# Dispatch phase: PSUM evacuation of every step shared between ScalarE and VectorE, with new semaphore counts and fewer filler matmuls

A Trainium2 kernel in raw Bass, reviewed for correctness before it was run.

## The reference

~~~python
import numpy as np
import jax
import jax.numpy as jnp
def _softmax(x, axis=-1):
    return jax.nn.softmax(x, axis=axis)
def _gelu(x):
    return jax.nn.gelu(x, approximate=True)
def _silu(x):
    return jax.nn.silu(x)
def _sigmoid(x):
    return jax.nn.sigmoid(x)
def _layernorm(x, axis=-1, eps=1e-05):
    m = jnp.mean(x, axis=axis, keepdims=True)
    v = jnp.var(x, axis=axis, keepdims=True)
    return (x - m) / jnp.sqrt(v + eps)
def _scatter_add(tgt, idx, src, axis=0):
    return tgt.at[idx].add(src)
def _segment_sum(src, seg, n):
    return jax.ops.segment_sum(src, seg, n)
kernel_name = 'mk_decoder_postln_d1_seqx_r4_4069ca'
def setup_inputs(seed: int=0):
    np.random.seed(seed)
    _w = jnp.asarray
    def _rec_inputs():
        import jax
        import jax.numpy as jnp
        _rk = jax.random.key(seed)
        x = -0.0002928 + 1 * jax.random.normal(jax.random.fold_in(_rk, 1), (16, 256, 256), jnp.float32)
        _lenS = 256 - jax.random.randint(jax.random.fold_in(_rk, 7), (16,), 0, max(1, 256 // 4) + 1, jnp.int32)
        _lenS2 = 256 - jax.random.randint(jax.random.fold_in(_rk, 8), (16,), 0, max(1, 256 // 4) + 1, jnp.int32)
        _ctx_1024P = jax.random.normal(jax.random.fold_in(_rk, 11), (16, 16, 256), jnp.float32)
        _ctx_1024c = jax.random.dirichlet(jax.random.fold_in(_rk, 511), 0.3 * jnp.ones((16,), jnp.float32), (16, 256))
        _ctx_1024t = jnp.einsum('bsk,bkd->bsd', _ctx_1024c, _ctx_1024P)
        _ctx_1024t = _ctx_1024t * jax.lax.rsqrt(jnp.mean(jnp.square(_ctx_1024t)) + 1e-12) * 0.953939
        ctx_1024 = 2.81802e-05 + 1.00001 * (_ctx_1024t + 0.3 * jax.random.normal(jax.random.fold_in(_rk, 611), (16, 256, 256), jnp.float32))
        _validS = jnp.arange(256)[None, :] < _lenS[:, None]
        _validS2 = jnp.arange(256)[None, :] < _lenS2[:, None]
        _causal = jnp.tril(jnp.ones((256, 256), dtype=bool))
        mask_BxS2_bk1 = jnp.broadcast_to(_validS2[:, :], (16, 256))
        return (x, ctx_1024, mask_BxS2_bk1)
    x, ctx_1024, mask_BxS2_bk1 = _rec_inputs()
    def _L0_attn_setup():
        import jax, jax.numpy as jnp
        import numpy as np
        import math
        B_, S_, D_, R_, NC_, NK_, SD_, KK_ = (4, 512, 256, 128, 64, 8192, 64, 8)
        def _reference_tuple_inner(x, A, Bm, W_imp, W_router, compress, K, V):
            B, S, D = x.shape
            kk = KK_
            xB = jnp.einsum('bsd,de->sbe', x, Bm)
            def step(h, u):
                h = h @ A + u
                return (h, None)
            h0 = jnp.zeros((B, A.shape[0]), x.dtype)
            h_final, _ = jax.lax.scan(step, h0, xB)
            h_proj = h_final @ W_imp.T
            importance = jax.nn.softmax(jnp.einsum('bsd,bd->bs', x, h_proj), axis=-1)
            token_pref = jax.nn.softmax(jnp.einsum('bsd,nd->bsn', x, W_router), axis=-1)
            neuron_w = jnp.einsum('bs,bsn->bn', importance, token_pref)
            neuron_w = neuron_w / (neuron_w.sum(-1, keepdims=True) + 1e-08)
            shared_compress = jnp.einsum('bn,ndr->bdr', neuron_w, compress)
            Q = jnp.einsum('bsd,bdr->bsr', x, shared_compress)
            scores = jnp.einsum('bsr,nr->bsn', Q, K) / math.sqrt(K.shape[1])
            topk_scores, topk_idx = jax.lax.top_k(scores, kk)
            weights = jax.nn.softmax(topk_scores, axis=-1)
            selected_V = V[topk_idx]
            output = jnp.einsum('bskd,bsk->bsd', selected_V, weights)
            return (output, importance, neuron_w, topk_idx, weights)
        key = jax.random.key(seed)
        ks = jax.random.split(key, 8)
        return {'x': jax.random.normal(ks[0], (B_, S_, D_), jnp.float32), 'A': jax.random.normal(ks[1], (SD_, SD_), jnp.float32) * 0.01, 'Bm': jax.random.normal(ks[2], (D_, SD_), jnp.float32) * 0.01, 'W_imp': jax.random.normal(ks[3], (D_, SD_), jnp.float32) * 0.02, 'W_router': jax.random.normal(ks[4], (NC_, D_), jnp.float32) * 0.02, 'compress': jax.random.normal(ks[5], (NC_, D_, R_), jnp.float32) * (1.0 / math.sqrt(D_)), 'K': jax.random.normal(ks[6], (NK_, R_), jnp.float32) * 0.02, 'V': jax.random.normal(ks[7], (NK_, D_), jnp.float32) * 0.02}
    _L0_attn_all = _L0_attn_setup()
    _L0_attn_in = {k: v for k, v in _L0_attn_all.items() if k in ('A', 'Bm', 'W_imp', 'W_router', 'compress', 'K', 'V')}
    del _L0_attn_all
    def _L0_xattn_setup():
        import jax, jax.numpy as jnp
        import numpy as np
        B, N, M = (4, 256, 1024)
        DQ, DC = (256, 256)
        H, DH = (16, 64)
        INNER = H * DH
        SCALE = DH ** (-0.5)
        key = jax.random.key(seed)
        ks = jax.random.split(key, 6)
        x = jax.random.normal(ks[0], (B, N, DQ), dtype=jnp.float32)
        context = jax.random.normal(ks[1], (B, M, DC), dtype=jnp.float32)
        mask = jax.random.bernoulli(ks[2], 0.9, (B, M))
        Wq = jax.random.normal(ks[3], (DQ, INNER), dtype=jnp.float32) / np.sqrt(DQ)
        Wkv = jax.random.normal(ks[4], (DC, 2 * INNER), dtype=jnp.float32) / np.sqrt(DC)
        Wo = jax.random.normal(ks[5], (INNER, DQ), dtype=jnp.float32) / np.sqrt(INNER)
        bo = jnp.zeros((DQ,), dtype=jnp.float32)
        return {'x': x, 'context': context, 'mask': mask, 'Wq': Wq, 'Wkv': Wkv, 'Wo': Wo, 'bo': bo}
    _L0_xattn_all = _L0_xattn_setup()
    _L0_xattn_in = {k: v for k, v in _L0_xattn_all.items() if k in ('Wq', 'Wkv', 'Wo', 'bo')}
    del _L0_xattn_all
    def _L0_ffn_setup():
        import jax, jax.numpy as jnp
        import numpy as np
        DM = 256
        NEXPERTS = 32
        EXPERTSETS = 4
        EXPERTSIZE = 32
        BATCH, SEQ = (4, 512)
        key = jax.random.key(seed)
        k0, k1, k2, k3 = jax.random.split(key, 4)
        scale = 0.02
        x = jax.random.normal(k0, (BATCH, SEQ, DM), jnp.float32)
        controller = jax.random.normal(k1, (DM, NEXPERTS, EXPERTSETS), jnp.float32) * scale
        f1 = jax.random.normal(k2, (DM, NEXPERTS, EXPERTSETS, EXPERTSIZE), jnp.float32) * scale
        bias = jnp.zeros((NEXPERTS, EXPERTSETS, EXPERTSIZE), jnp.float32)
        f2 = jax.random.normal(k3, (NEXPERTS, EXPERTSETS, EXPERTSIZE, DM), jnp.float32) * scale
        return {'x': x, 'controller': controller, 'f1': f1, 'bias': bias, 'f2': f2}
    _L0_ffn_all = _L0_ffn_setup()
    _L0_ffn_in = {k: v for k, v in _L0_ffn_all.items() if k in ('controller', 'f1', 'bias', 'f2')}
    del _L0_ffn_all
    return {'x': x, 'ctx_1024': ctx_1024, 'mask_BxS2_bk1': mask_BxS2_bk1, 'L0_attn_A': _L0_attn_in['A'], 'L0_attn_Bm': _L0_attn_in['Bm'], 'L0_attn_W_imp': _L0_attn_in['W_imp'], 'L0_attn_W_router': _L0_attn_in['W_router'], 'L0_attn_compress': _L0_attn_in['compress'], 'L0_attn_K': _L0_attn_in['K'], 'L0_attn_V': _L0_attn_in['V'], 'L0_xattn_Wq': _L0_xattn_in['Wq'], 'L0_xattn_Wkv': _L0_xattn_in['Wkv'], 'L0_xattn_Wo': _L0_xattn_in['Wo'], 'L0_xattn_bo': _L0_xattn_in['bo'], 'L0_ffn_controller': _L0_ffn_in['controller'], 'L0_ffn_f1': _L0_ffn_in['f1'], 'L0_ffn_bias': _L0_ffn_in['bias'], 'L0_ffn_f2': _L0_ffn_in['f2']}
def reference(x, ctx_1024, mask_BxS2_bk1, L0_attn_A, L0_attn_Bm, L0_attn_W_imp, L0_attn_W_router, L0_attn_compress, L0_attn_K, L0_attn_V, L0_xattn_Wq, L0_xattn_Wkv, L0_xattn_Wo, L0_xattn_bo, L0_ffn_controller, L0_ffn_f1, L0_ffn_bias, L0_ffn_f2):
    import jax
    import jax.numpy as jnp
    def _L0_attn_ref(x, A, Bm, W_imp, W_router, compress, K, V):
        import jax, jax.numpy as jnp
        import numpy as np
        import math
        B_, S_, D_, R_, NC_, NK_, SD_, KK_ = (4, 512, 256, 128, 64, 8192, 64, 8)
        def _reference_tuple_inner(x, A, Bm, W_imp, W_router, compress, K, V):
            B, S, D = x.shape
            kk = KK_
            xB = jnp.einsum('bsd,de->sbe', x, Bm)
            def step(h, u):
                h = h @ A + u
                return (h, None)
            h0 = jnp.zeros((B, A.shape[0]), x.dtype)
            h_final, _ = jax.lax.scan(step, h0, xB)
            h_proj = h_final @ W_imp.T
            importance = jax.nn.softmax(jnp.einsum('bsd,bd->bs', x, h_proj), axis=-1)
            token_pref = jax.nn.softmax(jnp.einsum('bsd,nd->bsn', x, W_router), axis=-1)
            neuron_w = jnp.einsum('bs,bsn->bn', importance, token_pref)
            neuron_w = neuron_w / (neuron_w.sum(-1, keepdims=True) + 1e-08)
            shared_compress = jnp.einsum('bn,ndr->bdr', neuron_w, compress)
            Q = jnp.einsum('bsd,bdr->bsr', x, shared_compress)
            scores = jnp.einsum('bsr,nr->bsn', Q, K) / math.sqrt(K.shape[1])
            topk_scores, topk_idx = jax.lax.top_k(scores, kk)
            weights = jax.nn.softmax(topk_scores, axis=-1)
            selected_V = V[topk_idx]
            output = jnp.einsum('bskd,bsk->bsd', selected_V, weights)
            return (output, importance, neuron_w, topk_idx, weights)
        return _reference_tuple_inner(x, A, Bm, W_imp, W_router, compress, K, V)[0]
    def _L0_xattn_ref(x, context, mask, Wq, Wkv, Wo, bo):
        import jax, jax.numpy as jnp
        import numpy as np
        B, N, M = (4, 256, 1024)
        DQ, DC = (256, 256)
        H, DH = (16, 64)
        INNER = H * DH
        SCALE = DH ** (-0.5)
        q = x @ Wq
        kv = context @ Wkv
        k, v = jnp.split(kv, 2, axis=-1)
        def heads(t):
            b, s, _ = t.shape
            return t.reshape(b, s, H, DH).transpose(0, 2, 1, 3)
        q, k, v = (heads(q), heads(k), heads(v))
        sim = jnp.einsum('bhid,bhjd->bhij', q, k) * SCALE
        max_neg = -jnp.finfo(sim.dtype).max
        sim = jnp.where(mask[:, None, None, :], sim, max_neg)
        sim = jnp.clip(sim, -5.0, 5.0)
        attn = jax.nn.softmax(sim, axis=-1)
        out = jnp.einsum('bhij,bhjd->bhid', attn, v)
        out = out.transpose(0, 2, 1, 3).reshape(x.shape[0], x.shape[1], INNER)
        return out @ Wo + bo
    def _L0_ffn_ref(x, controller, f1, bias, f2):
        import jax, jax.numpy as jnp
        import numpy as np
        DM = 256
        NEXPERTS = 32
        EXPERTSETS = 4
        EXPERTSIZE = 32
        BATCH, SEQ = (4, 512)
        B, L, d = x.shape
        t = controller.shape[1]
        g = L // t
        grouped = x.reshape(B, g, t, d)
        logits = jnp.einsum('bgtd,des->bgtes', grouped, controller)
        tie = jnp.linspace(0.0, 1e-06, t, dtype=logits.dtype).reshape(t, 1, 1)
        logits = logits + tie
        perm = (logits == jnp.max(logits, axis=-3, keepdims=True)).astype(x.dtype)
        perm = jax.lax.stop_gradient(perm)
        dispatched = jnp.einsum('bgtd,bgtes->bgesd', grouped, perm)
        inner = jax.nn.relu(jnp.einsum('bgesd,desf->bgesf', dispatched, f1) + bias)
        intermediate = jnp.einsum('bgesf,esfd->bgesd', inner, f2)
        out = jnp.einsum('bgesd,bgtes->bgtd', intermediate, perm)
        return out.reshape(B, L, d)
    x = _layernorm(x + _L0_attn_ref(x, L0_attn_A, L0_attn_Bm, L0_attn_W_imp, L0_attn_W_router, L0_attn_compress, L0_attn_K, L0_attn_V), axis=-1)
    x = _layernorm(x + _L0_xattn_ref(x, ctx_1024, mask_BxS2_bk1, L0_xattn_Wq, L0_xattn_Wkv, L0_xattn_Wo, L0_xattn_bo), axis=-1)
    x = _layernorm(x + _L0_ffn_ref(x, L0_ffn_controller, L0_ffn_f1, L0_ffn_bias, L0_ffn_f2), axis=-1)
    return x
_drawn_inputs = setup_inputs
def setup_inputs(seed=0):
    import zlib
    import numpy as np
    out = dict(_drawn_inputs(seed))
    spreads = {'L0_xattn_bo': (0.0, 0.1), 'L0_ffn_bias': (0.0, 0.522)}
    factors = {'L0_attn_A': 8.0,
     'L0_attn_Bm': 8.0,
     'L0_attn_W_imp': 8.0,
     'L0_attn_W_router': 8.0,
     'L0_attn_compress': 6.649,
     'L0_attn_K': 6.651,
     'L0_attn_V': 6.578}
    for name, (base, spread) in spreads.items():
        noise = np.random.default_rng([zlib.crc32(name.encode()), seed]).standard_normal(out[name].shape)
        drawn = base * np.exp(spread * noise) if base else spread * noise
        out[name] = jnp.asarray(drawn.astype(out[name].dtype))
    for name, factor in factors.items():
        out[name] = (out[name] * factor).astype(out[name].dtype)
    return out
~~~

## The kernel before

This version passed the check below.

Parts that the change does not touch are left out, as marked.

~~~python
from contextlib import ExitStack
import numpy as np
import concourse.bass as bass
from concourse import mybir
F32 = mybir.dt.float32
F32R = mybir.dt.float32r
U32 = mybir.dt.uint32
U8 = mybir.dt.uint8
ALU = mybir.AluOpType
ACT = mybir.ActivationFunctionType
AX = mybir.AxisListType.X
P = 128
B, S, D = 16, 256, 256
KT = D // P
TT = S // P
SD = 64
NC = 64
R = 128
NK = 8192
TOPK = 8
KW = 1024
H, DH = 16, 64
INNER = H * DH
NP = H // 2
GT = 32
SLOTS = 128
F = 32
NG = B * S // GT
NT = B * S // P
NQ = SLOTS // 4
RAD = 16
EPS = 1e-5
K_SCALE = float(R) ** -0.5
A_SCALE = float(DH) ** -0.5
E_LO, E_HI = float(np.exp(np.float32(-5.0))), float(np.exp(np.float32(5.0)))
PRE_PE = {k: n + 1 for n, k in enumerate(("scan1", "scan2", "hproj", "imp_pe", "impT_pe", "nw_pe", "nwT_pe"))}
PRE_DVE = {k: n + 1 for n, k in enumerate(("scan1_evac", "scan2_evac", "hm_evac", "imp_max", "imp_sm", "uw_done",
                                           "nw_done", "nd_done"))}
NG_SC = 8
CB = 512
CH = 2048
NCH = NK // CH
PER = CH // CB
SCORES = NK // CB
NEX = 10
U = 4
NF = 6
NI = 3
AHEAD = 12
# ... lines 50 to 65 left out
NS = 13
SEL = 8
XN = 8
JOB = {key: n for n, key in enumerate(key for c in range(-3, B + 1) for key in turn_jobs(c))}
def build(nc, x, xT, xTs, ctxT, mcol, A, AT, BmT, WimpT, WrT, comp, KmT, V, Wq, Wk, Wv, Wo, bo, ctrl, f1, fb, f2,
          ident, eye2, spread, tie, cidx, out):
    rsc = nc.dram_tensor("den_scratch", [4, 2, 4, S], F32, kind="Internal").ap()
    scd = nc.dram_tensor("shared_compress", [B * KT, P * R], F32, kind="Internal").ap()
    x2d = nc.dram_tensor("x2_scratch", [B * S, D], F32, kind="Internal").ap()
    with ExitStack() as ctx:
        names = {}
        def sem(name):
            if name not in names:
                names[name] = ctx.enter_context(nc.semaphore(name))
            return names[name]
        def sb(stack, name, shape, dt=F32):
            return stack.enter_context(nc.sbuf_tensor(name, shape, dt))
        def ps(name, cols):
            return ctx.enter_context(nc.psum_tensor(name, [P, cols], F32))
# ... lines 85 to 90 left out
        set2 = [big[:, 0:2 * CB], big[:, 2 * CB:4 * CB], simb]
        set4 = [bank4, side[:, :].rearrange("p (g c) -> p g c", g=4)]
        pp = [side[:, (2 + i) * CB:(3 + i) * CB] for i in range(2)]
        scb = [scp[0][:, 0:CB], scp[0][:, CB:2 * CB], scp[1][:, 0:CB]]
# ... lines 95 to 126 left out
        imx = sb(pre, "imp_small", [P, 4])
        rte = sb(pre, "router_exp", [P, NT, NC])
        rmx = sb(pre, "router_max", [P, NT])
        rsm = sb(pre, "router_sum", [P, NT])
        rrc = sb(pre, "router_recip", [P, NT])
        uwd = sb(pre, "token_weight_diag", [P, TT, B * B])
        rtT = sb(pre, "router_T", [P, 4, 512])
# ... lines 134 to 187 left out
        mx = sb(exl, "logit_max", [P, 8])
        pt = [sb(exl, f"perm{u}", [P, SLOTS]) for u in range(4)]
        spr = sb(exl, "row_spread", [P, 4, P])
        hb = [sb(exl, f"hidden{u}", [P, NG]) for u in range(4)]
        dtt = sb(exl, "dispatchedT", [P, NT, KT, SLOTS, 4])
        d2 = exl.enter_context(ExitStack())
        f1q = [sb(d2, f"f1_quads{u}", [P, KT, 2 * P]) for u in range(NF)]
# ... lines 195 to 231 left out
        TURNS = range(-4, B + 1)
# ... lines 233 to 246 left out
        WCHUNKS = [(w, n, k) for n, w in ((2, Wv), (1, Wk), (0, Wq)) for k in range(KT)]
        @block.sync
        def _(sp):
# ... lines 250 to 270 left out
            for c in TURNS:
# ... lines 272 to 296 left out
                for h in range(2):
# ... lines 298 to 306 left out
                    if h == 0 and 0 <= a < B:
                        need(sp, "x1_done", TT * a)
                        sp.dma_start(acc[:, 1, :], xn_v[a, 1]).then_inc(sem("xn_in1"), 16)
            for n in range(NT):
                need(sp, "out_done", n + 1)
                sp.dma_start(out_t[n], xall[:, n // 2, n % 2, :]).then_inc(sem(f"out_stored{n % 4}"), 16)
            for u in range(4):
                sp.wait_ge(sem(f"out_stored{u}"), 16 * NT // 4)
        @block.tensor
        def _(pe):
# ... lines 317 to 582 left out
            def perm_transpose(n):
                need(pe, "perm_done", n // 2 + 1)
                return mm(set4[n % 2][:, 0, D:D + P], pma[:, n * P:(n + 1) * P], idn[:, :])
            def busy(n):
                return mm(set4[n % 2][:, 2, D:D + P], idn[:, :], idn[:, :])
            def last_output(tile, pairs):
                key = ("WO", B - 1, tile)
                for n in pairs:
                    last = mm(job_bank(key)[:, 0:D], qt[:, n, tile * P:(tile + 1) * P], wo[:, n, :],
                              start=(n == 0), stop=(n == NP - 1))
                return last
            def spread(i):
                return mm(sp_[i // 2][:, (i % 2) * S:(i % 2 + 1) * S], spr[:, i, :], rden[:, :])
            def dispatch(n):
                for k in range(KT):
                    for g in range(4):
                        r = slice(GT * g, GT * (g + 1))
                        last = mm(set4[n % 2][:, g, k * P:(k + 1) * P], xall[r, n // 2, n % 2, k * P:(k + 1) * P],
                                  pt[n % 4][r, :])
                return last
            def expert_in(q):
                j, i = q // 2, q % 2
                need(pe, f"fq_in{j % NF}", 32 * (j // NF + 1))
                if q >= 2:
                    hidden_done(pe, q - 2)
                for k in range(KT):
                    for s in range(4):
                        r = slice(F * s, F * (s + 1))
                        last = mm(pp[q % 2][r, 0:NG], f1q[j % NF][:, k, i * P + F * s:i * P + F * (s + 1)], dtt[:, :, k, 4 * q + s, :], k == 0, k == KT - 1)
                last.then_inc(sem("ffn1_pe"), 1)
            def expert_out(j):
                hidden_done(pe, 2 * j)
                hidden_done(pe, 2 * j + 1)
                if j >= 1:
                    unit_done(pe, 2 * j - 2)
                if j >= 2:
                    unit_done(pe, 2 * j - 3)
                for i in range(2):
                    for k in range(KT):
                        for s in range(4):
                            r = slice(F * s, F * (s + 1))
                            c0 = s % 2 * CB + (2 * i + k) * NG
                            last = mm(set2[(2 * j + s // 2) % 3][:, c0:c0 + NG], f2q[j % NF][r, i, k * P:(k + 1) * P],
                                      hb[(2 * j + i) % 4][r, :])
                last.then_inc(sem("ffn2_pe"), 1)
            def inter_transpose(n):
                need(pe, "inter_evac", n - 2)
                for g in range(4):
                    for k in range(KT):
                        c0 = g * D + k * P
                        last = nc.tensor.transpose(set2[n % 3][:, c0:c0 + P], dtt[:, n, k, :, g], idn[:, :])
                last.then_inc(sem("inter_pe"), 1)
            def collect(n):
                need(pe, "inter_evac", n + 1)
                need(pe, "sum3", n - 1)
                for g in range(4):
                    t0 = n * P + GT * g
                    last = mm(pp[n % 2][GT * g:GT * (g + 1), 0:D], pma[:, t0:t0 + GT], it_[n % NI][:, g, :])
                last.then_inc(sem("comb_pe"), 1)
            need(pe, "logits", B - 2)
            need(pe, "x2T_evac", B - 1)
            perm_transpose(0).then_inc(sem("disp_pe0"), 1)
            need(pe, "ot_done", 2 * B - 1)
            job_free(pe, ("WO", B - 1, 0))
            job_free(pe, ("WO", B - 1, 1))
            last_output(0, range(0, 4))
            need(pe, "spread_in", 16)
            need(pe, "exp_done", H * B)
            need(pe, "rden_done", 2 * B)
            spread(0)
            spread(1).then_inc(sem("spread_pe"), 1)
            spread(2)
            spread(3).then_inc(sem("spread_pe"), 1)
            last_output(1, range(0, 4))
            for tile in range(TT):
                need(pe, "ot_last", 1)
                last_output(tile, (4, 5))
                need(pe, "ot_last", 2)
                last_output(tile, (6, 7)).then_inc(full(("WO", B - 1, tile)), 1)
            need(pe, "logits", B - 1)
            for n in range(-1, NT):
                if n >= 0:
                    need(pe, ("disp_act", "disp_dve")[n % 2], n // 2 + 1)
                    x2_there(pe, n // 2)
                    if n == 1:
                        for t in range(TT):
                            job_done(pe, ("WO", B - 1, t))
                    if n == XN + 2:
                        need(pe, "x2T_evac", B)
                    if n == XN + 5:
                        need(pe, "logits", B)
                    dispatch(n)
                    last = busy(n)
                if n + 2 < NT:
                    last = perm_transpose(n + 2)
                if n == XN:
                    need(pe, "x2_done", B)
                    for t in range(2):
                        for k in range(KT):
                            last = nc.tensor.transpose(set4[0][:, 1 + 2 * t, D + k * P:D + (k + 1) * P],
                                                       xall[:, B - 1, t, k * P:(k + 1) * P], idn[:, :])
                if n == XN + 3:
                    for k in range(KT):
                        last = mm(set4[1][:, 3, D:2 * D], ctr[:, k, :],
                                  xbt[(B - 1) % 2][:, k, :, :].rearrange("p t s -> p (t s)"), k == 0, k == KT - 1)
                last.then_inc(sem(f"disp_pe{n % 2}"), 1)
            pe.wait_ge(sem("disp_act"), NT // 2 + 1)
            pe.wait_ge(sem("disp_dve"), NT // 2 + 1)
            for j in range(-1, NQ // 2):
                if 2 * j + 3 < NQ:
                    expert_in(2 * j + 2)
                    expert_in(2 * j + 3)
                if j >= 0:
                    expert_out(j)
            unit_done(pe, NQ - 2)
            unit_done(pe, NQ - 1)
            for n in range(-2, NT):
                if n + 2 < NT:
                    inter_transpose(n + 2)
                if n >= 0:
                    collect(n)
        @block.scalar
        def _(act):
            for dst, src in ((pw[:, 0, :], eye2), (qw[:, 0, :], eye2), (wrt[:, :, :], WrT), (wit[:, :], WimpT),
                             (idn[:, :], ident)):
                act.dma_start(dst, src).then_inc(sem("small_in"), 16)
            def key_hi(n):
                act.wait_ge(sem(f"k_in{n}"), 16)
                nc.scalar.copy(kh[:, n * KW:(n + 1) * KW], kraw[:, n * KW:(n + 1) * KW]).then_inc(sem("k_hi"), 1)
            def router_exp(n):
                act.wait_ge(sem("router_sub"), n + 1)
                nc.scalar.activation(rte[:, 8 * n:8 * n + 8, :], rte[:, 8 * n:8 * n + 8, :], ACT.Exp)\
                    .then_inc(sem("router_exp"), 1)
            def router_out(n):
                act.wait_ge(sem("router_pe"), n + 1)
                nc.scalar.copy(rtT[:, n, :], rt_bank[n]).then_inc(sem("router_evac"), 1)
            for hf in range(2):
                act.wait_ge(sem("ba_pe"), hf + 1)
                for k in range(KT):
                    nc.scalar.copy(ba[:, k, 8 * hf:8 * hf + 8, :].rearrange("p a b -> p (a b)"), (sp_, pp)[hf][k][:, :])\
                        .then_inc(sem("ba_evac"), 1)
            router_out(0)
            router_out(1)
            act.wait_ge(sem("xs_in3"), 16)
            for n in range(NK // KW):
                act.dma_start(kraw[:, n * KW:(n + 1) * KW], KmT[:, n * KW:(n + 1) * KW]).then_inc(sem(f"k_in{n}"), 16)
            for dst, src in ((bob[:, :], bo), (cix[:, :, :], cidx), (mcu[:, :, :], mcol)):
                act.dma_start(dst, src).then_inc(sem("main_const"), 16)
            key_hi(0)
            router_out(2)
            router_exp(0)
            router_out(3)
            key_hi(1)
            router_exp(1)
            router_exp(2)
            act.wait_ge(sem("pre_dve"), PRE_DVE["imp_max"])
            nc.scalar.activation(impe[:, :], pp[0][:, 0:S], ACT.Exp, bias=imx[:, 0:1], accum_out=imx[:, 1:2])\
                .then_inc(sem("imp_exp"), 1)
            router_exp(3)
            for n in range(2, NK // KW):
                key_hi(n)
            for g in range(0, NG_SC, 2):
                act.wait_ge(sem("sc_pe"), g + 1)
                nc.scalar.copy(scs[:, g * 512:(g + 1) * 512], bank4[:, g % 4, :]).then_inc(sem("sc_act"), 1)
            act.wait_ge(sem("main_ready"), 1)
            def weight_hi(n):
                w, i, k = WCHUNKS[n]
                act.wait_ge(sem(f"w_in{n}"), 16)
                nc.scalar.copy(wh[:, i, k, :], wraw[:, 1, i, k, :]).then_inc(sem("w_hi"), 1)
            def weights8(batch, tile):
                need(act, "idx_done", TT * batch + tile + 1)
                nc.scalar.activation(w8[:, tile, :], v8[:, tile, :], ACT.Exp, bias=nb[:, tile:tile + 1], scale=K_SCALE,
                                     accum_out=wsum[:, tile, 0:1]).then_inc(sem("w8_exp"), 1)
            def score_out(c, e):
                n, batch, tile, r = score_block(c, e)
                if not 0 <= batch < B:
                    return
                need(act, "score_full", n + 1)
                if n % PER == 0:
                    need(act, "cand_done", n // PER - 1)
                i = n % PER
                nc.scalar.copy(srow[n // PER % 2][:, i * CB:(i + 1) * CB], scb[n % 3]).then_inc(sem("score_evac"), 1)
            def x1_hi(batch, tile):
                need(act, "x1T_pe", TT * batch + tile + 1)
                nc.scalar.copy(x1h[:, :, tile * P:(tile + 1) * P],
                               sp_[tile][:, 0:D].rearrange("p (k s) -> p k s", k=KT)).then_inc(sem("x1_hi"), 1)
            def exps(c, p):
# ... lines 770 to 775 left out
            def heads_out(key, to):
                job_full(act, key)
                nc.scalar.copy(to, job_bank(key)[:, :]).then_inc(free(key), 1)
            def select(c, i):
                j = select_step(c, i)[0]
                if j is not None:
                    need(act, "x2T_pe", j + 1)
                    need(act, "logit_pe", j - 1)
                    nc.scalar.copy(xbt[j % 2][:, :, :, :].rearrange("p k t s -> p (k t s)"), scb[0])\
                        .then_inc(sem("x2T_evac"), 1)
            for c in TURNS:
                m, a = c + 1, c + 2
                cross, mid, prep = (0 <= b < B for b in (c, m, a + 1))
                for j in range(4):
                    if cross:
                        need(act, "ot_done", 2 * (c - 1) + 1 + j // 2)
                        heads_out(("K", c, j), kt[:, 2 * j:2 * j + 2, :].rearrange("p a s -> p (a s)"))
                    score_out(c, j)
                for e in range(4, 8):
                    score_out(c, e)
                for j in range(4):
                    if cross and j == 3:
                        exps(c, 0)
                    if cross:
                        heads_out(("Q", c, j), qt[:, 2 * j:2 * j + 2, :].rearrange("p a s -> p (a s)"))
                    score_out(c, 8 + j)
                    if mid and j == 1:
                        weights8(m, 1)
                if prep:
                    key = ("q", a + 1, 0)
                    job_full(act, key)
                    nc.scalar.copy(qth[(a + 1) % 2][:, :], job_bank(key)[:, 0:S]).then_inc(sem("q_hi"), 1)
                for j in range(NP // 2):
                    if cross and j:
                        exps(c, 2 * j)
                    select(c, 2 * j)
                    if cross and j:
                        heads_out(("PV", c, j - 1), qt[:, 2 * j - 2:2 * j, :].rearrange("p a s -> p (a s)"))
                    if cross:
                        exps(c, 2 * j + 1)
                    select(c, 2 * j + 1)
                    for e in range(4):
                        score_out(c, 12 + 4 * j + e)
                    if c == -2 and j < 3:
                        weight_hi(2 * j)
                        weight_hi(2 * j + 1)
                    if mid and j == 0:
                        need(act, "ct_in", 16 * (m + 1))
                        nc.scalar.copy(cth[:, :, :], ct[:, :, :]).then_inc(sem("ctx_hi"), 1)
                if cross:
                    heads_out(("PV", c, NP // 2 - 1), qt[:, NP - 2:NP, :].rearrange("p a s -> p (a s)"))
                for j in range(4):
                    if mid:
                        heads_out(("V", m, j), vv[:, j // 2, 512 * (j % 2):512 * (j % 2) + 512])
                    score_out(c, 28 + j)
                    if 0 <= a < B and j == 1:
                        weights8(a, 0)
                if mid:
                    x1_hi(m, 0)
                    x1_hi(m, 1)
            def hidden(q):
                need(act, "ffn1_pe", q + 1)
                need(act, "ffn2_pe", q // 2 - 1)
                nc.scalar.activation(hb[q % 4][:, :], pp[q % 2][:, 0:NG], ACT.Relu, bias=fbt[:, q:q + 1])\
                    .then_inc(sem("hidden_act"), 1)
            def expert_evac(u):
                need(act, "ffn2_pe", u // 2 + 1)
                src = set2[u % 3].rearrange("p (s i k n g) -> p i n k s g", s=2, i=2, k=KT, g=4)
                for i in range(2):
                    s0 = 4 * u + 4 * i
                    last = nc.scalar.copy(dtt[:, :, :, s0:s0 + 2, :], src[:, i])
                last.then_inc(sem("ffn2_act"), 1)
            def inter_out(n):
                need(act, "inter_pe", n + 1)
                need(act, "comb_pe", n - NI + 1)
                for i in range(2):
                    last = nc.scalar.copy(it_[n % NI][:, 2 * i:2 * i + 2, :].rearrange("p g d -> p (g d)"),
                                          set2[n % 3][:, i * CB:(i + 1) * CB])
                last.then_inc(sem("inter_evac"), 1)
            for n in range(-2, NT, 2):
                need(act, "disp_pe0", n // 2 + 2)
                if n >= 0:
                    last = nc.scalar.copy(dtt[:, n, :, :, :], set4[0][:, :, 0:D].rearrange("p g (k s) -> p k s g", k=KT))
                if n + 2 < NT:
                    last = nc.scalar.copy(pt[(n + 2) % 4][:, :], set4[0][:, 0, D:D + P])
                last.then_inc(sem("disp_act"), 1)
                if n == XN:
                    need(act, "logit_pe", B - 2)
                    nc.scalar.copy(xbt[(B - 1) % 2][:, :, :, :],
                                   set4[0][:, 1:4:2, D:2 * D].rearrange("p t (k s) -> p k t s", k=KT))\
                        .then_inc(sem("x2T_evac"), 1)
            act.wait_ge(sem("fb_in"), 16)
            for j in range(-1, NQ // 2):
                if 2 * j + 3 < NQ:
                    hidden(2 * j + 2)
                if j >= 0:
                    expert_evac(2 * j)
            for n in range(NT):
                inter_out(n)
        @block.vector
        def _(dve):
            def after(name, ins, n):
                ins.then_inc(sem(name), 1)
                dve.wait_ge(sem(name), n)
            after("v_const", nc.vector.memset(hm[:, :, :, :], 0.0), 1)
            after("v_const", nc.vector.memset(neghalf[:, :], -0.5), 2)
            after("v_const", nc.vector.memset(nd[:, :, :], 0.0), 3)
            after("v_const", nc.vector.memset(uwd[:, :, :], 0.0), 4)
            def power(r):
                dve.wait_ge(sem("pow_pe"), r + 1)
                dst, n = (pw, 1 << r) if r < 4 else (qw, 1 << (r - 4))
                m = 7 if r == 7 else n
                last = nc.vector.tensor_copy(dst[:, n + 1:n + 1 + m, :].rearrange("p a b -> p (a b)"),
                                             scp[r % 2][:, 0:m * SD])
                if r < 7:
                    last = nc.vector.tensor_copy(tpw[r + 1][:, :], scp[r % 2][0:SD, 512:512 + 2 * SD])
                if r == 3:
                    last = nc.vector.tensor_copy(qw[:, 1, :], scp[r % 2][:, 7 * SD:8 * SD])
                last.then_inc(sem("pow_evac"), 1)
            def router(n):
                dve.wait_ge(sem("routerT_pe"), n + 1)
                src = tr_bank[n].rearrange("p (g n) -> p g n", n=NC)
                after("router_max", nc.vector.tensor_reduce(rmx[:, 8 * n:8 * n + 8], src, AX, ALU.max), n + 1)
                nc.vector.tensor_tensor(rte[:, 8 * n:8 * n + 8, :], src,
                                        rmx[:, 8 * n:8 * n + 8].unsqueeze(2).to_broadcast([P, 8, NC]),
                                        ALU.subtract).then_inc(sem("router_sub"), 1)
            def router_sum(n):
                dve.wait_ge(sem("router_exp"), n + 1)
                nc.vector.tensor_reduce(rsm[:, 8 * n:8 * n + 8], rte[:, 8 * n:8 * n + 8, :], AX, ALU.add)\
                    .then_inc(sem("router_sum"), 1)
            for r in range(8):
                power(r)
            dve.wait_ge(sem("pre_pe"), PRE_PE["scan1"])
            nc.vector.tensor_copy(gt[:, :, :].rearrange("p b j -> p (b j)"), pp[0][:, 0:B * RAD])\
                .then_inc(sem("pre_dve"), 1)
            router(0)
            dve.wait_ge(sem("pre_pe"), PRE_PE["scan2"])
            nc.vector.tensor_copy(ht[:, :], pp[1][0:SD, 0:B]).then_inc(sem("pre_dve"), 1)
            dve.wait_ge(sem("pre_pe"), PRE_PE["hproj"])
            for k in range(KT):
                last = nc.vector.tensor_copy(hm[:, k, :, :].rearrange("p (c j) m -> p c (j m)", j=4)[:, :, 0:4 * 32:33],
                                             pp[1][:, 32 + k * B:32 + (k + 1) * B].rearrange("p (c j) -> p c j", j=4))
            last.then_inc(sem("pre_dve"), 1)
            router(1)
            router(2)
            router_sum(0)
            router_sum(1)
            dve.wait_ge(sem("pre_pe"), PRE_PE["imp_pe"])
            nc.vector.tensor_reduce(imx[:, 0:1], pp[0][:, 0:S], AX, ALU.max, negate=True)\
                .then_inc(sem("pre_dve"), 1)
            router(3)
            dve.wait_ge(sem("imp_exp"), 1)
            after("imp_rec", nc.vector.reciprocal(imx[:, 2:3], imx[:, 1:2]), 1)
            nc.vector.tensor_scalar(impe[:, :], impe[:, :], imx[:, 2:3], None, ALU.mult).then_inc(sem("pre_dve"), 1)
            router_sum(2)
            router_sum(3)
            dve.wait_ge(sem("router_sum"), 4)
            after("router_rec", nc.vector.reciprocal(rrc[:, :], rsm[:, :]), 1)
            dve.wait_ge(sem("pre_pe"), PRE_PE["impT_pe"])
# ... lines 935 to 1059 left out
                if out:
                    residual2(p, 1, z)
                candidates(c, 1)
                if out:
                    for tile in range(TT):
                        job_done(dve, ("WO", p, tile))
                        own(nc.vector.bn_stats(st2[:, tile, :], z[:, tile, :]))
                        own(nc.vector.bn_aggr(ag2[:, tile, :], st2[:, tile, :]))
                    nc.vector.tensor_scalar(ve2[:, :], ag2[:, :, 1], EPS, None, ALU.add).then_inc(sem("sum2_done"), 1)
                candidates(c, 2)
                if prep:
                    key = ("q", a + 1, 0)
                    need(dve, "q_hi", a + 2)
                    nc.vector.tensor_tensor(qtl[(a + 1) % 2][:, :], job_bank(key)[:, 0:S],
                                            qth[(a + 1) % 2][:, :].bitcast(F32), ALU.subtract).then_inc(free(key), 1)
                if out and p < B - 1:
                    x2_norm(p)
                candidates(c, 3)
                select(c, (0, 1))
                if mid:
                    value_norm(m, 0)
                    value_sum(m, 1, range(TOPK))
                candidates(c, 4)
                select(c, (2, 3))
                if cross:
                    den_inverse(c, 0)
                if attn:
                    merge(a, 0)
                if mid:
                    value_norm(m, 1)
                candidates(c, 5)
                select(c, (4, 5, 6, 7))
                if cross:
                    den_inverse(c, 1)
                if c == B - 1:
                    job_done(dve, ("PV", c, 2))
                    job_done(dve, ("PV", c, 3))
                    for i in range(2):
                        hs = slice(4 + 2 * i, 6 + 2 * i)
                        need(dve, "spread_pe", i + 1)
                        nc.vector.tensor_tensor(qt[:, hs, :], qt[:, hs, :],
                                                sp_[i].rearrange("p (a s) -> p a s", s=S), ALU.mult).then_inc(sem("ot_last"), 1)
                candidates(c, 6)
                candidates(c, 7)
                if mid:
                    x1_lo(m, 0)
                    x1_lo(m, 1)
            def hidden(q):
                need(dve, "ffn1_pe", q + 1)
                need(dve, "ffn2_pe", q // 2 - 1)
                nc.vector.tensor_scalar(hb[q % 4][:, :], pp[q % 2][:, 0:NG], fbt[:, q:q + 1], 0.0, ALU.add, ALU.max)\
                    .then_inc(sem("hidden_dve"), 1)
            def expert_evac(u):
                need(dve, "ffn2_pe", u // 2 + 1)
                src = set2[u % 3].rearrange("p (s i k n g) -> p i n k s g", s=2, i=2, k=KT, g=4)
                for i in range(2):
                    s0 = 4 * u - 2 + 4 * i
                    last = nc.vector.tensor_copy(dtt[:, :, :, s0:s0 + 2, :], src[:, i])
                last.then_inc(sem("ffn2_dve"), 1)
            def residual(n):
                u = n % U
                need(dve, "comb_pe", n + 1)
                z = xall[:, n // 2, n % 2, :]
                after("sum3", nc.vector.tensor_tensor(z, pp[n % 2][:, 0:D], z, ALU.add), n + 1)
                own(nc.vector.bn_stats(st3[u][:, :], z))
                need(dve, "rstd3", n - U + 1)
                nc.vector.bn_aggr(ag3[u][:, :], st3[u][:, :]).then_inc(sem("aggr3"), 1)
            def norm3(n):
                u = n % U
                need(dve, "aggr3", n + 1)
                need(dve, "rstd3", n + 1)
                z = xall[:, n // 2, n % 2, :]
                nc.vector.tensor_scalar(z, z, ag3[u][:, 0:1], rs3[u][:, :], ALU.subtract,
                                        ALU.mult).then_inc(sem("out_done"), 1)
            for n in range(-1, NT, 2):
                need(dve, "disp_pe1", n // 2 + 2)
                if n >= 0:
                    last = nc.vector.tensor_copy(dtt[:, n, :, :, :], set4[1][:, :, 0:D].rearrange("p g (k s) -> p k s g", k=KT))
                if n + 2 < NT:
                    last = nc.vector.tensor_copy(pt[(n + 2) % 4][:, :], set4[1][:, 0, D:D + P])
                last.then_inc(sem("disp_dve"), 1)
                if n == 1:
                    x2_norm(B - 1)
                if n == XN + 3:
                    perm(B - 1, set4[1][:, 3, D:2 * D])
            dve.wait_ge(sem("fb_in"), 16)
            for j in range(-1, NQ // 2):
                if 2 * j + 3 < NQ:
                    hidden(2 * j + 3)
                if j >= 0:
                    expert_evac(2 * j + 1)
            for n in range(NT + 2):
                if n < NT:
                    residual(n)
                if n >= 2:
                    norm3(n - 2)
        @block.gpsimd
        def _(pool):
            for n in range(NK // KW):
                pool.wait_ge(sem("k_hi"), n + 1)
                ks = slice(n * KW, (n + 1) * KW)
                nc.gpsimd.tensor_tensor(kl[:, ks], kraw[:, ks], kh[:, ks].bitcast(F32), ALU.subtract)\
                    .then_inc(sem("k_lo"), 1)
            pool.wait_ge(sem("main_ready"), 1)
            for n, (w, i, k) in enumerate(WCHUNKS):
                pool.wait_ge(sem("w_hi"), n + 1)
                nc.gpsimd.tensor_tensor(wl[:, i, k, :], wraw[:, 1, i, k, :], wh[:, i, k, :].bitcast(F32),
                                        ALU.subtract).then_inc(sem("w_lo"), 1)
            def gather(batch, tile, ks):
                if ks[0] == 0:
                    need(pool, "sum_done", TT * batch + tile)
                    need(pool, "idx_done", TT * batch + tile + 1)
                for k in ks:
                    pool.indirect_dma_start(out=vg[:, k, :], out_offset=None, in_=V_rows,
                                            in_offset=bass.IndirectOffsetOnAxis(ap=i8[:, tile, k:k + 1], axis=0))\
                        .then_inc(sem("vg_in"), 16)
            def rstd1(batch, tile):
                need(pool, "sum_done", TT * batch + tile + 1)
                nc.gpsimd.tensor_tensor(rs[:, tile:tile + 1], ve[:, tile:tile + 1], neghalf[:, 0:1], ALU.pow)\
                    .then_inc(sem("rstd1"), 1)
            for c in TURNS:
                m, a, p = c + 1, c + 2, c - 1
                cross, mid, attn, out = (0 <= b < B for b in (c, m, a, p))
                if cross:
                    need(pool, "x1T_pe", TT * (c + 1))
                    for tile in range(TT):
                        last = nc.gpsimd.tensor_tensor(x1[c % 2][:, tile, :], x1[c % 2][:, tile, :], bob[:, :], ALU.add)
                    last.then_inc(sem("bo_done"), 1)
                if mid:
                    rstd1(m, 0)
                if mid:
                    gather(m, 1, range(0, 5 if cross and m < B - 1 else TOPK))
                if out:
                    need(pool, "sum2_done", p + 1)
                    nc.gpsimd.tensor_tensor(rs2[:, :], ve2[:, :], neghalf[:, :], ALU.pow).then_inc(sem("rstd2"), 1)
                for h in range(H):
                    if cross:
                        i = H * c + h
                        need(pool, "exp_done", i + 1)
                        for k in range(KT):
                            last = nc.gpsimd.tensor_scalar(ex[i % NEX][:, k, :], ex[i % NEX][:, k, :], ub[:, k, c:c + 1],
                                                           E_LO, ALU.min, ALU.max)
                        last.then_inc(sem("clip_done"), 1)
                    if cross and m < B - 1 and h == 1:
                        gather(m, 1, (5,))
                    if cross and m < B - 1 and h == 3:
                        gather(m, 1, (6, 7))
                    if mid and h == 5:
                        need(pool, "ctx_hi", m + 1)
                        nc.gpsimd.tensor_tensor(ctl[:, :, :], ct[:, :, :], cth[:, :, :].bitcast(F32), ALU.subtract)\
                            .then_inc(sem("ctx_lo"), 1)
                    if mid and h == 9:
                        rstd1(m, 1)
                if attn:
                    gather(a, 0, range(0, 5))
# ... lines 1215 to 1225 left out
            for j in range(NQ // 2):
                need(pool, "ffn2_pe", j - NF + 1)
                pool.dma_start(f1q[j % NF][:, :, :], f1[:, :, 2 * j * P:2 * (j + 1) * P]).then_inc(sem(f"fq_in{j % NF}"), 16)
                pool.dma_start(f2q[j % NF][:, :, :], f2_t[j]).then_inc(sem(f"fq_in{j % NF}"), 16)
            for n in range(NT):
                u = n % U
                need(pool, "aggr3", n + 1)
# ... lines 1233 to 1236 left out
def kernel(**inp):
# ... lines 1238 to 1285 left out
    for name, v in arrays.items():
        v = np.ascontiguousarray(v)
        feed[f"in_{name}"] = v
        args.append(nc.dram_tensor(f"in_{name}", v.shape, _mybir.dt.from_np(v.dtype), kind="ExternalInput").ap())
    o = nc.dram_tensor("out_x3", (B * S, D), _mybir.dt.float32, kind="ExternalOutput").ap()
# ... lines 1291 to 1294 left out
~~~

## The change

The dispatch loop ping-pongs between two four-bank PSUM sets, and before the change ScalarE drained every even step alone and VectorE every odd step alone. Now both engines drain each step together: ScalarE copies the first two banks and the transposed permutation tile, and VectorE copies the last two banks. Each set is therefore freed sooner. TensorE waits on both evacuation semaphores with per-step counts, and the filler matmul `busy(n)` stays only on odd steps.

~~~diff
--- before.py
+++ after.py
@@ -661,19 +661,21 @@
                 last_output(tile, (6, 7)).then_inc(full(("WO", B - 1, tile)), 1)
             need(pe, "logits", B - 1)
             for n in range(-1, NT):
                 if n >= 0:
-                    need(pe, ("disp_act", "disp_dve")[n % 2], n // 2 + 1)
+                    need(pe, "disp_act", n + 1)
+                    need(pe, "disp_dve", n - 1)
                     x2_there(pe, n // 2)
                     if n == 1:
                         for t in range(TT):
                             job_done(pe, ("WO", B - 1, t))
                     if n == XN + 2:
                         need(pe, "x2T_evac", B)
                     if n == XN + 5:
                         need(pe, "logits", B)
-                    dispatch(n)
-                    last = busy(n)
+                    last = dispatch(n)
+                    if n % 2:
+                        last = busy(n)
                 if n + 2 < NT:
                     last = perm_transpose(n + 2)
                 if n == XN:
                     need(pe, "x2_done", B)
@@ -685,10 +687,10 @@
                     for k in range(KT):
                         last = mm(set4[1][:, 3, D:2 * D], ctr[:, k, :],
                                   xbt[(B - 1) % 2][:, k, :, :].rearrange("p t s -> p (t s)"), k == 0, k == KT - 1)
                 last.then_inc(sem(f"disp_pe{n % 2}"), 1)
-            pe.wait_ge(sem("disp_act"), NT // 2 + 1)
-            pe.wait_ge(sem("disp_dve"), NT // 2 + 1)
+            pe.wait_ge(sem("disp_act"), NT + 2)
+            pe.wait_ge(sem("disp_dve"), NT)
             for j in range(-1, NQ // 2):
                 if 2 * j + 3 < NQ:
                     expert_in(2 * j + 2)
                     expert_in(2 * j + 3)
@@ -851,14 +853,15 @@
                 for i in range(2):
                     last = nc.scalar.copy(it_[n % NI][:, 2 * i:2 * i + 2, :].rearrange("p g d -> p (g d)"),
                                           set2[n % 3][:, i * CB:(i + 1) * CB])
                 last.then_inc(sem("inter_evac"), 1)
-            for n in range(-2, NT, 2):
-                need(act, "disp_pe0", n // 2 + 2)
+            for n in range(-2, NT):
+                need(act, f"disp_pe{n % 2}", n // 2 + 2)
                 if n >= 0:
-                    last = nc.scalar.copy(dtt[:, n, :, :, :], set4[0][:, :, 0:D].rearrange("p g (k s) -> p k s g", k=KT))
+                    last = nc.scalar.copy(dtt[:, n, :, :, 0:2],
+                                          set4[n % 2][:, 0:2, 0:D].rearrange("p g (k s) -> p k s g", k=KT))
                 if n + 2 < NT:
-                    last = nc.scalar.copy(pt[(n + 2) % 4][:, :], set4[0][:, 0, D:D + P])
+                    last = nc.scalar.copy(pt[(n + 2) % 4][:, :], set4[n % 2][:, 0, D:D + P])
                 last.then_inc(sem("disp_act"), 1)
                 if n == XN:
                     need(act, "logit_pe", B - 2)
                     nc.scalar.copy(xbt[(B - 1) % 2][:, :, :, :],
@@ -1130,15 +1133,13 @@
                 need(dve, "rstd3", n + 1)
                 z = xall[:, n // 2, n % 2, :]
                 nc.vector.tensor_scalar(z, z, ag3[u][:, 0:1], rs3[u][:, :], ALU.subtract,
                                         ALU.mult).then_inc(sem("out_done"), 1)
-            for n in range(-1, NT, 2):
-                need(dve, "disp_pe1", n // 2 + 2)
-                if n >= 0:
-                    last = nc.vector.tensor_copy(dtt[:, n, :, :, :], set4[1][:, :, 0:D].rearrange("p g (k s) -> p k s g", k=KT))
-                if n + 2 < NT:
-                    last = nc.vector.tensor_copy(pt[(n + 2) % 4][:, :], set4[1][:, 0, D:D + P])
-                last.then_inc(sem("disp_dve"), 1)
+            for n in range(NT):
+                need(dve, f"disp_pe{n % 2}", n // 2 + 2)
+                nc.vector.tensor_copy(dtt[:, n, :, :, 2:4],
+                                      set4[n % 2][:, 2:4, 0:D].rearrange("p g (k s) -> p k s g", k=KT))\
+                    .then_inc(sem("disp_dve"), 1)
                 if n == 1:
                     x2_norm(B - 1)
                 if n == XN + 3:
                     perm(B - 1, set4[1][:, 3, D:2 * D])
~~~

## The check

The check is the build for the chip, then a run in the instruction-level simulator with its race detector on. The run must end, and the outputs must be finite and agree with the reference within bounds. The ways it can end:

A. it passes
B. a data race: two accesses to the same memory (SBUF, PSUM or DRAM) that nothing orders, a PSUM bank conflict among them
C. a semaphore race: a wait that different increments can meet, or an increment or clear that is not ordered with a wait and can change what the wait sees
D. deadlock or hang: instructions wait on each other for ever, whether the build finds the cycle, the simulator stops, or the run times out
E. NaN or inf turns up in an output or on the way
F. wrong values: finite, but they differ from the reference by more than the check allows
G. a read of memory that was never written or still holds another tile's data, or an access out of bounds
H. the build refuses the kernel: no space, an operand or instruction that the hardware rules do not allow, or a check of the builder such as low-precision accumulation
I. the chip stops the program with an error

## The review, before the run

**Semaphore counts.** `perm_transpose(0)` and then every even `n` raise `disp_pe0`. Every odd `n`, starting at -1, raises `disp_pe1`. After PE trip n the matching semaphore holds n//2+2, for example 1 at n=-1, 6 at n=8 and 7 at n=11. Both consumers wait for exactly n//2+2.

ACT now increments on every trip from -2, so after trip n `disp_act` is n+3. DVE starts at 0, so `disp_dve` is n+1. PE's `need(pe, "disp_act", n + 1)` therefore means ACT trip n-2, and `need(pe, "disp_dve", n - 1)` means DVE trip n-2. The final waits `NT + 2` and `NT` match. Each semaphore has one producing engine, so no wait is ambiguous.

**Dispatch PSUM, write after read.** `dispatch(n)` and `perm_transpose(n+2)` overwrite `set4[n%2]` only after both engines have finished trip n-2. Safe.

**`pt`.** All four tiles are now written by ACT. Trip n writes `pt[(n+2)%4]`, last read by `dispatch(n-2)`, and PE trip n has already completed. The read in `dispatch(n)` is covered by `disp_act >= n+1`. Safe.

**`dtt`.** ACT writes `[..., 0:2]` and DVE writes `[..., 2:4]`. The bytes are interleaved but disjoint, and `expert_evac` already interleaves the two engines this way. Source and destination are both [P, 2, 128, 2]. `expert_in` starts after both final waits. Safe.

**Progress.** PE n=4 now needs DVE trip 2, which follows `x2_norm(B - 1)`. That depends on Pool's `rstd2` and visibly on no later PE trip. PE n=10 needs trips 8 of both engines plus `x2T_evac`, and all of these are reachable. No cycle found.

**Late logits.** PE n=11 writes `set4[1]` bank 3. DVE reads it in `perm(B - 1, set4[1][:, 3, D:2 * D])` after its own trip 11. ACT touches only banks 0 and 1 of that set. PE n=13 waits for `logits` B. Safe.

**Removed `busy` on even steps.** Nothing reads its output. `last` is now the dispatch matmul or a later transpose, so the increment still follows the whole step.

**Least trusted: trip XN = 8 on `set4[0]`.** PE puts the last batch's x2 transposes in banks 1 and 3, columns D:2D, and then raises `disp_pe0` to 6. ACT, after its ordinary copies, runs the unchanged read `set4[0][:, 1:4:2, D:2 * D]`, which covers banks 1 and 3.

Previously ACT was the only reader of `set4[0]`. Now DVE trip 8, released by the same `disp_pe0 >= 6`, reads `set4[n % 2][:, 2:4, 0:D]`, which covers banks 2 and 3. Both engines read bank 3 on all 128 partitions.

ACT waits only for `disp_pe0` and `need(act, "logit_pe", B - 2)`, and never for `disp_dve` 9. DVE does not wait for `x2T_evac`. PE collects both at n=10, after both reads, so it orders neither against the other.

The columns are disjoint, so no byte is shared. The Trainium skill's PSUM page nevertheless counts a ScalarE read against a VectorE read of one bank and quadrant as a collision, even at disjoint columns. ACT's two earlier copies probably put its x2 read behind DVE's copy in time, but that is luck and not an edge. A wait on `disp_dve >= XN + 1` before the ACT read would close it.

The remaining doubt is whether the detector reports two reads of one bank. If it checks only pairs with a write, the values are right and the version passes. Omitted lines could also hold a wait on the old `disp_act` or `disp_dve` counts.

Chances: A 29%, B 61%, C 2%, D 3%, E 1%, F 2%, G 1%, H 1%, I 0%.

Forecast: B

## The result

The version failed with a data race.

~~~text
PsumBankConflict: PSUM bank conflict (core 0): Activation READ(score_bank) and the earlier DVE READ(score_bank) both use PSUM bank 3, partitions 0-31, and nothing orders them: the earlier instruction is DVE instruction #1265 and engine Activation is only synchronized with DVE instructions through #1263. Two engines may not access one 2048-byte PSUM bank within the same 32-partition quadrant at the same time, reads included and whether or not their bytes overlap (here partitions 0-127 on DVE and 0-127 on Activation): the bank is one single-ported RAM per partition and the hardware does not arbitrate. On trn2 the NEFF runs to completion and NRT reports TRAINIUM_NC_ERROR_TYPE_PSUM_COLLISION (NRT_EXEC_COMPLETED_WITH_ERR, code 1004), a colliding read can return corrupted data and a colliding Activation or DVE write is mostly dropped; measured for every pairing of a PE write, an Activation read or write and a DVE read or write in one block, clean across quadrants and across banks. Order the two with a semaphore wait, or put them on different banks. (neuron-cc's scheduler fences such pairs, in a pass concourse does not run; Tile serializes the accesses to each PSUM bank.)
Prior Instruction I-15021 : DVE TensorCopy wait:S[disp_pe0]>=6 out=[dt.float32@dispatchedT_set+8194:[[32768, 128], [4, 256], [1, 2]]] in=[dt.float32@score_bank_set+1024:[[2048, 128], [1, 256], [512, 2]]]  update:S[disp_dve]++1
Current Instruction I-12091 : ACT TensorCopy wait:S[logit_pe]>=14 out=[dt.float32@x2T_pair1_set:[[512, 128], [1, 512]]] in=[dt.float32@score_bank_set+768:[[2048, 128], [128, 2], [1024, 2], [1, 128]]]  update:S[x2T_evac]++1
~~~

## The repair

A later version passed the same check. Against the failing version:

~~~diff
--- before.py
+++ after.py
@@ -858,18 +858,19 @@
                 need(act, f"disp_pe{n % 2}", n // 2 + 2)
                 if n >= 0:
                     last = nc.scalar.copy(dtt[:, n, :, :, 0:2],
                                           set4[n % 2][:, 0:2, 0:D].rearrange("p g (k s) -> p k s g", k=KT))
                 if n + 2 < NT:
                     last = nc.scalar.copy(pt[(n + 2) % 4][:, :], set4[n % 2][:, 0, D:D + P])
                 last.then_inc(sem("disp_act"), 1)
                 if n == XN:
                     need(act, "logit_pe", B - 2)
+                    need(act, "disp_dve", XN + 1)
                     nc.scalar.copy(xbt[(B - 1) % 2][:, :, :, :],
                                    set4[0][:, 1:4:2, D:2 * D].rearrange("p t (k s) -> p k t s", k=KT))\
                         .then_inc(sem("x2T_evac"), 1)
             act.wait_ge(sem("fb_in"), 16)
             for j in range(-1, NQ // 2):
                 if 2 * j + 3 < NQ:
                     hidden(2 * j + 2)
                 if j >= 0:
                     expert_evac(2 * j)
~~~

## Why

**The fault.** The ACT read guarded by `if n == XN:` was not edited. Its neighbour was. It reads `set4[0][:, 1:4:2, D:2 * D]`, which is banks 1 and 3 of `set4[0]`, columns 256 to 511. Those hold the last batch's x2 transposes, which PE places there in trip 8.

Before the change, ACT drained every even step and DVE every odd step. ACT was therefore the only drain reader of `set4[0]`, and its own program order separated the trip-8 drain from the x2 read. After the change, DVE also drains part of every step: `set4[n % 2][:, 2:4, 0:D]`. At n=8 that is banks 2 and 3 of `set4[0]`, so bank 3 has a reader on each engine.

**Matching the message to the code.**
- The DVE output starts at `dispatchedT_set+8194`. One step of `dtt` is KT × SLOTS × 4 = 2 × 128 × 4 = 1024 elements, and 8 × 1024 + 2 = 8194. This is trip 8, group 2.
- Its wait, `S[disp_pe0]>=6`, is 8 // 2 + 2.
- Its input starts at element 1024, and a bank holds 512 fp32 values. The pattern `[1, 256], [512, 2]` covers columns 0 to 255 of banks 2 and 3.
- The ACT input starts at 768, which is bank 1, column 256. The step `[1024, 2]` jumps two banks, so it covers banks 1 and 3. Its output `x2T_pair1_set` is `xbt[(B - 1) % 2]`, and its wait `S[logit_pe]>=14` is B - 2.

**Why nothing orders the two.** One increment, `disp_pe0` reaching 6, releases DVE's copy and ACT's trip 8. ACT then waits only on `logit_pe`, which is a PE count. The printed DVE code has no wait for `x2T_evac`. PE gathers both results at n=10, after both reads.

The latest that ACT knows of DVE at this point comes through PE. Trip 8 of PE ran `need(pe, "disp_dve", n - 1)`, a wait for 7, which is DVE trip 6. Trips 6, 7 and 8 of DVE each issue one copy. If waits take no number of their own, #1263, #1264 and #1265 are those three copies, which fits "only synchronized with DVE instructions through #1263".

**The repair.** The added line is `need(act, "disp_dve", XN + 1)`. DVE raises `disp_dve` once per trip from n=0, so a count of 9 means trip 8's copy has completed. ACT then reads bank 3 strictly afterwards. This is a real ordering edge, so it cures the fault and does not merely silence the check.

It adds no cycle. DVE trip 8 needs `disp_pe0` at 6, and ACT has already passed that wait before it reaches the new line. No later DVE access collides with the read: DVE's next drain of `set4[0]` is trip 10, released by PE trip 10, which waits for `x2T_evac` B.

The ordinary drains needed no change, because within a step ACT takes banks 0 and 1 and DVE takes banks 2 and 3. The new PE counts, the move of all `pt` copies to ACT and the removed `busy` matmuls are also unrelated. The repair touches none of them, and the repaired version passes.

**Not settled.** Nothing shown says whether the two reads would actually overlap in time. The bodies of `need` and the other helpers are left out, so the instruction numbering above is a consistent reading and not a proof.

## On a chip

It could do harm. The Trainium skill's PSUM page reports that a ScalarE read overlapping a VectorE read in one bank and quadrant, even at disjoint columns, raises `PSUM_COLLISION` (status 1004) and mostly returns wrong data, here in the transposed copy of x2 that feeds the last logits or in the dispatched tokens. Whether the two reads would meet in time is shown by nothing here: both start from one semaphore value, but ACT has two copies to finish first.

## The review in hindsight

The forecast was right, with the exact pair named. The deciding step was to go back to a read that the diff had not touched and ask whether it still had its bank to itself: "Previously ACT was the only reader of `set4[0]`. Now DVE trip 8, released by the same `disp_pe0 >= 6`, reads `set4[n % 2][:, 2:4, 0:D]`".

It then turned both slices into bank numbers, found bank 3 in each, and looked for an edge in both directions: no `disp_dve` wait on ACT, no `x2T_evac` wait on DVE, and PE joining the two only at n=10. Its proposed wait, `disp_dve >= XN + 1`, is the repair line.

The main doubt it left, whether the detector reports two reads, is answered by the message: "reads included and whether or not their bytes overlap". The remark that ACT's earlier copies probably separate the reads in time was an estimate that no run tests, and the review gave it no weight as ordering.

## What to carry to other kernels

When a drain that belonged to one engine is split across two, list every other access to the same PSUM banks by either engine, especially one-off accesses on a special trip that the change leaves alone. Program order on one engine may have been the only thing that kept them apart. Compare by bank and 32-partition quadrant, not by bytes: by the Trainium skill's PSUM page, ScalarE and VectorE reads of one bank and quadrant that overlap in time collide even at disjoint columns. Being released by the same increment does not order two engines with each other, so where their accesses share a bank and quadrant, look for a wait, direct or through a third engine, that puts one after the other's completion.
